# Common down-projection LoRA folded into the wo transposes through PSUM accumulation, with the set-up groups reordered and their banks reassigned

A Trainium2 kernel in raw Bass, reviewed for correctness before it was run.

## The reference

~~~python
import numpy as np
import jax
import jax.numpy as jnp
def _softmax(x, axis=-1):
    return jax.nn.softmax(x, axis=axis)
def _gelu(x):
    return jax.nn.gelu(x, approximate=True)
def _silu(x):
    return jax.nn.silu(x)
def _sigmoid(x):
    return jax.nn.sigmoid(x)
def _layernorm(x, axis=-1, eps=1e-05):
    m = jnp.mean(x, axis=axis, keepdims=True)
    v = jnp.var(x, axis=axis, keepdims=True)
    return (x - m) / jnp.sqrt(v + eps)
def _scatter_add(tgt, idx, src, axis=0):
    return tgt.at[idx].add(src)
def _segment_sum(src, seg, n):
    return jax.ops.segment_sum(src, seg, n)
kernel_name = 'mk_cond_resid_d1_seqx_r4_6250b3'
def setup_inputs(seed: int=0):
    np.random.seed(seed)
    _w = jnp.asarray
    def _rec_inputs():
        import jax
        import jax.numpy as jnp
        _rk = jax.random.key(seed)
        x = -0.0003929 + 0.9999 * jax.random.normal(jax.random.fold_in(_rk, 1), (8, 256, 256), jnp.float32)
        _lenS = 256 - jax.random.randint(jax.random.fold_in(_rk, 7), (8,), 0, max(1, 256 // 4) + 1, jnp.int32)
        _lenS2 = 256 - jax.random.randint(jax.random.fold_in(_rk, 8), (8,), 0, max(1, 256 // 4) + 1, jnp.int32)
        itok_B_0_7 = jax.random.randint(jax.random.fold_in(_rk, 11), (8,), 0, 8, jnp.int32)
        return (x, itok_B_0_7)
    x, itok_B_0_7 = _rec_inputs()
    def _L0_cond_setup():
        import jax, jax.numpy as jnp
        import numpy as np
        B, S, D, F = (32, 128, 256, 1024)
        R_COMMON, R_DOMAIN, E = (16, 16, 8)
        ALPHA = 2.0
        def _expert_lora(x, expert_ids, Wa, Wb):
            Ab = Wa[expert_ids]
            Bb = Wb[expert_ids]
            low = jnp.einsum('bsd,brd->bsr', x, Ab)
            return ALPHA * jnp.einsum('bsr,bor->bso', low, Bb)
        key = jax.random.key(seed)
        ks = jax.random.split(key, 12)
        sd = lambda k, shape: jax.random.normal(k, shape, dtype=jnp.float32) * (1.0 / np.sqrt(shape[-1]))
        return {'hidden_states': jax.random.normal(ks[0], (B, S, D), dtype=jnp.float32), 'expert_ids': jax.random.randint(ks[1], (B,), 0, E, dtype=jnp.int32), 'wi': sd(ks[2], (F, D)), 'wo': sd(ks[3], (D, F)), 'common_wi_a': sd(ks[4], (R_COMMON, D)), 'common_wi_b': sd(ks[5], (F, R_COMMON)), 'common_wo_a': sd(ks[6], (R_COMMON, F)), 'common_wo_b': sd(ks[7], (D, R_COMMON)), 'experts_wi_a': sd(ks[8], (E, R_DOMAIN, D)), 'experts_wi_b': sd(ks[9], (F, R_DOMAIN)) * jnp.ones((E, 1, 1)) * 0.0 + sd(ks[9], (E, F, R_DOMAIN)), 'experts_wo_a': sd(ks[10], (E, R_DOMAIN, F)), 'experts_wo_b': sd(ks[11], (E, D, R_DOMAIN))}
    _L0_cond_all = _L0_cond_setup()
    _L0_cond_in = {k: v for k, v in _L0_cond_all.items() if k in ('wi', 'wo', 'common_wi_a', 'common_wi_b', 'common_wo_a', 'common_wo_b', 'experts_wi_a', 'experts_wi_b', 'experts_wo_a', 'experts_wo_b')}
    del _L0_cond_all
    return {'x': x, 'itok_B_0_7': itok_B_0_7, 'L0_cond_wi': _L0_cond_in['wi'], 'L0_cond_wo': _L0_cond_in['wo'], 'L0_cond_common_wi_a': _L0_cond_in['common_wi_a'], 'L0_cond_common_wi_b': _L0_cond_in['common_wi_b'], 'L0_cond_common_wo_a': _L0_cond_in['common_wo_a'], 'L0_cond_common_wo_b': _L0_cond_in['common_wo_b'], 'L0_cond_experts_wi_a': _L0_cond_in['experts_wi_a'], 'L0_cond_experts_wi_b': _L0_cond_in['experts_wi_b'], 'L0_cond_experts_wo_a': _L0_cond_in['experts_wo_a'], 'L0_cond_experts_wo_b': _L0_cond_in['experts_wo_b']}
def reference(x, itok_B_0_7, L0_cond_wi, L0_cond_wo, L0_cond_common_wi_a, L0_cond_common_wi_b, L0_cond_common_wo_a, L0_cond_common_wo_b, L0_cond_experts_wi_a, L0_cond_experts_wi_b, L0_cond_experts_wo_a, L0_cond_experts_wo_b):
    import jax
    import jax.numpy as jnp
    def _L0_cond_ref(hidden_states, expert_ids, wi, wo, common_wi_a, common_wi_b, common_wo_a, common_wo_b, experts_wi_a, experts_wi_b, experts_wo_a, experts_wo_b):
        import jax, jax.numpy as jnp
        import numpy as np
        B, S, D, F = (32, 128, 256, 1024)
        R_COMMON, R_DOMAIN, E = (16, 16, 8)
        ALPHA = 2.0
        def _expert_lora(x, expert_ids, Wa, Wb):
            Ab = Wa[expert_ids]
            Bb = Wb[expert_ids]
            low = jnp.einsum('bsd,brd->bsr', x, Ab)
            return ALPHA * jnp.einsum('bsr,bor->bso', low, Bb)
        x = hidden_states
        hidden_i = jnp.einsum('bsd,fd->bsf', x, wi)
        hidden_i += ALPHA * jnp.einsum('bsr,fr->bsf', jnp.einsum('bsd,rd->bsr', x, common_wi_a), common_wi_b)
        hidden_i += _expert_lora(x, expert_ids, experts_wi_a, experts_wi_b)
        hidden_i = jax.nn.relu(hidden_i)
        hidden_o = jnp.einsum('bsf,df->bsd', hidden_i, wo)
        hidden_o += ALPHA * jnp.einsum('bsr,dr->bsd', jnp.einsum('bsf,rf->bsr', hidden_i, common_wo_a), common_wo_b)
        hidden_o += _expert_lora(hidden_i, expert_ids, experts_wo_a, experts_wo_b)
        return hidden_o
    x = x + _L0_cond_ref(x, itok_B_0_7, L0_cond_wi, L0_cond_wo, L0_cond_common_wi_a, L0_cond_common_wi_b, L0_cond_common_wo_a, L0_cond_common_wo_b, L0_cond_experts_wi_a, L0_cond_experts_wi_b, L0_cond_experts_wo_a, L0_cond_experts_wo_b)
    return x
_drawn_inputs = setup_inputs
def setup_inputs(seed=0):
    import zlib
    import numpy as np
    out = dict(_drawn_inputs(seed))
    spreads = {}
    factors = {}
    for name, (base, spread) in spreads.items():
        noise = np.random.default_rng([zlib.crc32(name.encode()), seed]).standard_normal(out[name].shape)
        drawn = base * np.exp(spread * noise) if base else spread * noise
        out[name] = jnp.asarray(drawn.astype(out[name].dtype))
    for name, factor in factors.items():
        out[name] = (out[name] * factor).astype(out[name].dtype)
    return out
~~~

## The kernel before

This version passed the check below.

~~~python
from contextlib import ExitStack
import concourse.bass as bass
from concourse import mybir
F32 = mybir.dt.float32
F32R = mybir.dt.float32r
I32 = mybir.dt.int32
ALU = mybir.AluOpType
ACT = mybir.ActivationFunctionType
HI, LO = 0, 1
ALPHA = 2.0
def conditional_ffn(nc, x, ids, wi, wo, c_wi_a, c_wi_b, c_wo_a, c_wo_b, e_wi_a, e_wi_b, e_wo_a, e_wo_b, out):
    P = 128
    B, S, D = x.shape
    F = wi.shape[0]
    E, R, _ = e_wi_a.shape
    KD = D // P
    MF = F // P
    PAIR = 2
    T = PAIR * S
    TT = T // P
    STEPS = B // PAIR
    ER = E * R
    BLK = 2 * R
    KL = 3 * R
    WIN = D + R
    WC = R + D + R
    BANK = 512
    WARM_UP = 16
    PB = BANK // P
    assert ER == P and T == BANK and STEPS * PAIR == B and 4 * BLK == P and 2 * R == 32
    B_PART, B_LO, LOW_LO = [HI, LO, HI, HI], BLK, 2 * BLK
    BO_PART, BO_LO, TL_LO = [LO, HI, HI], 0, 2 * R
    WIN_AT = [0, R]
    OUT_AT = [R, 0]
    RANK_AT = [0, D]
    xv = x.rearrange("b s d -> (b s) d").rearrange("(q t p) d -> q p t d", p=P, t=TT)
    ov = out.rearrange("b s d -> (b s) d").rearrange("(q t p) d -> q t p d", p=P, t=TT)
    bi_parts = nc.dram_tensor("bi_parts", [2, ER, F], F32, kind="Internal").ap()
    bo_parts = nc.dram_tensor("bo_parts", [2, ER, D], F32, kind="Internal").ap()
    with ExitStack() as ctx:
        def sb(name, shape, dt=F32):
            return ctx.enter_context(nc.sbuf_tensor(name, shape, dt))
        def sem(name):
            return ctx.enter_context(nc.semaphore(name))
        bank_h = [ctx.enter_context(nc.psum_tensor(f"bank_h{i}", [P, BANK], F32)) for i in range(4)]
        bank_o = [ctx.enter_context(nc.psum_tensor(f"bank_o{i}", [P, BANK], F32)) for i in range(2)]
        bank_x = [ctx.enter_context(nc.psum_tensor(f"bank_x{i}", [P, BANK], F32)) for i in range(2)]
        out_bank = [bank_h[0], bank_h[1], bank_o[0], bank_o[1]]
        tl_bank = [bank_h[2], bank_h[3], bank_h[2], bank_h[3]]
        ident = sb("ident", [P, P])
        warm = sb("warm", [P, 2])
        idt = sb("idt", [1, B], I32)
        wi_nat = sb("wi_nat", [P, MF, D])
        wo_nat = sb("wo_nat", [P, KD, F])
        ai_nat = sb("ai_nat", [ER, D])
        aic_nat = sb("aic_nat", [R, D])
        ao_nat = sb("ao_nat", [ER, F])
        aoc_nat = sb("aoc_nat", [KL, F])
        bi_raw = sb("bi_raw", [P, E, MF * R])
        bi_nat = sb("bi_nat", [P, MF, ER])
        bic_nat = sb("bic_nat", [P, MF, R])
        bo_raw = sb("bo_raw", [P, E, KD * R])
        bo_nat = sb("bo_nat", [P, KD, ER])
        boc_nat = sb("boc_nat", [P, KD, R])
        bi0_raw = sb("bi0_raw", [P, PAIR, MF, R])
        bi0_nat = sb("bi0_nat", [P, PAIR, MF, P])
        bo0_raw = sb("bo0_raw", [P, PAIR, KD, R])
        bo0_nat = sb("bo0_nat", [P, PAIR, KD, KL])
        boc0_nat = sb("boc0_nat", [P, KD, KL])
        wiT = [sb(f"wiT{s}", [P, KD, F], F32R) for s in (HI, LO)]
        aiT = [sb(f"aiT{s}", [P, KD * ER + KD * R], F32R) for s in (HI, LO)]
        aoT = [sb(f"aoT{s}", [P, MF, ER], F32R) for s in (HI, LO)]
        biT = [sb(f"biT{s}", [ER, F], F32R) for s in (HI, LO)]
        boT = [sb(f"boT{s}", [ER, D], F32R) for s in (HI, LO)]
        aoc_stack = sb("aoc_stack", [KL, F], F32R)
        boc_stack = sb("boc_stack", [KL, D], F32R)
        wcat = [sb(f"wcat{s}", [P, MF, WC], F32R) for s in (HI, LO)]
        ai_stack = sb("ai_stack", [P, PAIR, KD, P], F32R)
        bi_stack = sb("bi_stack", [P, PAIR, F], F32R)
        bo_stack = sb("bo_stack", [KL, PAIR, D], F32R)
        x_nat = sb("x_nat", [P, TT, D])
        x_res = sb("x_res", [P, TT, D])
        xT = [sb(f"xT{s}", [P, KD, T], F32R) for s in (HI, LO)]
        low_stack = sb("low_stack", [P, T], F32R)
        hid = [sb(f"hid{s}", [P, MF, T], F32R) for s in (HI, LO)]
        lo_sb = [sb(f"lo_sb{i}", [P, P // R, R]) for i in range(2)]
        lo_stack = [sb(f"lo_stack{i}", [KL, P], F32R) for i in range(2)]
        o_sb = sb("o_sb", [P, TT, D])
        ids_in, x_in = sem("ids_in"), sem("x_in")
        wi_in = [sem(f"wi_in{i}") for i in range(2)]
        wo_in, ai_in, ao_in, bi_in, bo_in = (sem(n) for n in ("wo_in", "ai_in", "ao_in", "bi_in", "bo_in"))
        bi0_in = [sem(f"bi0_in{b}") for b in range(PAIR)]
        bo0_in, bic_in, boc_in, aoc_in = (sem(n) for n in ("bo0_in", "bic_in", "boc_in", "aoc_in"))
        ident_zero, ident_ready = sem("ident_zero"), sem("ident_ready")
        nat_ready, bi0_common = sem("nat_ready"), sem("bi0_common")
        bi0_expert = [sem(f"bi0_expert{b}") for b in range(PAIR)]
        warm_ready = sem("warm_ready")
        wt_done, wt_hi, wt_out = sem("wt_done"), sem("wt_hi"), sem("wt_out")
        aoc_hi, aoc_lo = sem("aoc_hi"), sem("aoc_lo")
        common_ready = sem("common_ready")
        parts_out = sem("parts_out")
        ai_ready, ao_ready = sem("ai_ready"), [sem(f"ao_ready{b}") for b in range(PAIR)]
        bi_loaded, bo_loaded = sem("bi_loaded"), [sem(f"bo_loaded{b}") for b in range(PAIR)]
        res_ready = sem("res_ready")
        xt_done, xt_hi, xt_lo = sem("xt_done"), sem("xt_hi"), sem("xt_lo")
        low_done, low_hi, low_lo = sem("low_done"), sem("low_hi"), sem("low_lo")
        up_done, hid_hi, hid_lo = sem("up_done"), sem("hid_hi"), sem("hid_lo")
        main_done, lo_copied = sem("main_done"), sem("lo_copied")
        tl_done, tl_hi, tl_lo = sem("tl_done"), sem("tl_hi"), sem("tl_lo")
        fin_done, added, stored = sem("fin_done"), sem("added"), sem("stored")
        def group(name, bank, wait, tiles=(), products=(), hi=(), lo=(), add=()):
            return dict(name=name, bank=bank, wait=wait, tiles=tiles, products=products, hi=hi, lo=lo, add=add)
        def scatter(ap, n, at=0):
            def view(t):
                return t.rearrange("n (p j) -> n j p", j=n)[:, at:at + PB, :]
            return view(ap)
        def g_wi(k, half, bank):
            tiles = [(bank[:, i * P:(i + 1) * P], wi_nat[:, half * PB + i, k * P:(k + 1) * P]) for i in range(PB)]
            to = [wiT[s][:, k, half * BANK:(half + 1) * BANK] for s in (HI, LO)]
            return group(f"wi{k}{half}", bank, [(wi_in[half], 16)], tiles, hi=[(to[HI], bank[:, :], None)],
                         lo=[(to[LO], bank[:, :], to[HI], None)])
        def g_ai(bank):
            n = KD * ER + KD * R
            tiles = [(bank[:, k * ER:(k + 1) * ER], ai_nat[:, k * P:(k + 1) * P]) for k in range(KD)]
            tiles += [(bank[:, KD * ER + k * R:KD * ER + (k + 1) * R], aic_nat[:, k * P:(k + 1) * P]) for k in range(KD)]
            return group("ai", bank, [(ai_in, 32)], tiles, hi=[(aiT[HI][:, :], bank[:, 0:n], None)],
                         lo=[(aiT[LO][:, :], bank[:, 0:n], aiT[HI][:, :], None)])
        def g_bi0(b, half, bank):
            tiles = [(bank[:, i * P:(i + 1) * P], bi0_nat[:, b, half * PB + i, :]) for i in range(PB)]
            def rows(ap, at, n):
                return scatter(ap[at:at + n, b, :], MF, half * PB)
            src = bank[:, :].rearrange("n (j p) -> n j p", p=P)
            return group(f"bi0{b}{half}", bank, [(bi0_expert[b], 1), (bi0_common, b + 1)], tiles, hi=[(rows(bi_stack, 0, P), src, None)],
                         lo=[(rows(bi_stack, B_LO, BLK), src[B_LO:B_LO + BLK], rows(bi_stack, B_LO, BLK), None)])
        def columns_pk(ap):
            return ap.rearrange("n (p k) -> n k p", k=KD)
        def g_bo0(bank):
            tiles = [(bank[0:KL, (b * KD + k) * P:(b * KD + k + 1) * P], bo0_nat[:, b, k, :])
                     for b in range(PAIR) for k in range(KD)]
            hi, lo = [], []
            for b in range(PAIR):
                src = bank[0:KL, b * KD * P:(b + 1) * KD * P].rearrange("n (k p) -> n k p", p=P)
                lo_rows = columns_pk(bo_stack[BO_LO:BO_LO + R, b, :])
                hi.append((columns_pk(bo_stack[:, b, :]), src, None))
                lo.append((lo_rows, src[BO_LO:BO_LO + R], lo_rows, None))
            return group("bo0", bank, [(nat_ready, 1)], tiles, hi=hi, lo=lo)
        def g_boc(bank):
            tiles = [(bank[0:KL, k * P:(k + 1) * P], boc0_nat[:, k, :]) for k in range(KD)]
            src = bank[0:KL, 0:KD * P].rearrange("n (k p) -> n k p", p=P)
            lo_rows = columns_pk(boc_stack[BO_LO:BO_LO + R, :])
            return group("boc", bank, [(nat_ready, 1)], tiles, hi=[(columns_pk(boc_stack[:, :]), src, ALPHA)],
                         lo=[(lo_rows, src[BO_LO:BO_LO + R], lo_rows, ALPHA)])
        def g_fold(k, half, bank):
            f = slice(half * BANK, (half + 1) * BANK)
            wait = [(aoc_lo, 1), (wt_out, OUT["boc"])] if (k, half) == (0, 0) else []
            return group(f"fold{k}{half}", bank, wait,
                         products=[(bank[:, :], boc_stack[:, k * P:(k + 1) * P], aoc_stack[:, f])],
                         add=[(wo_nat[:, k, f], bank[:, :])])
        def g_wo(i, bank):
            tiles = [(bank[:, (jj * KD + k) * P:(jj * KD + k + 1) * P], wo_nat[:, k, (2 * i + jj) * P:(2 * i + jj + 1) * P])
                     for jj in range(2) for k in range(KD)]
            to = [wcat[s][:, 2 * i:2 * i + 2, R:R + D] for s in (HI, LO)]
            src = bank[:, :].rearrange("p (j d) -> p j d", d=D)
            return group(f"wo{i}", bank, [(wt_out, OUT["fold11"])] if i == 0 else [], tiles,
                         hi=[(to[HI], src, None)], lo=[(to[LO], src, to[HI], None)])
        def g_ao(half, bank):
            tiles = [(bank[:, i * ER:(i + 1) * ER], ao_nat[:, (half * PB + i) * P:(half * PB + i + 1) * P]) for i in range(PB)]
            to = [aoT[s][:, half * PB:(half + 1) * PB, :] for s in (HI, LO)]
            src = bank[:, :].rearrange("p (j n) -> p j n", n=ER)
            return group(f"ao{half}", bank, [(ao_in, 16)], tiles, hi=[(to[HI], src, None)],
                         lo=[(to[LO], src, to[HI], None)])
        def g_bi(half, bank):
            tiles = [(bank[:, i * P:(i + 1) * P], bi_nat[:, half * PB + i, :]) for i in range(PB)]
            src = bank[:, :].rearrange("n (j p) -> n j p", p=P)
            to = [scatter(biT[s][:, :], MF, half * PB) for s in (HI, LO)]
            return group(f"bi{half}", bank, [(nat_ready, 2)], tiles, hi=[(to[HI], src, None)],
                         lo=[(to[LO], src, to[HI], None)])
        def g_bo(bank):
            tiles = [(bank[:, k * P:(k + 1) * P], bo_nat[:, k, :]) for k in range(KD)]
            src = bank[:, 0:KD * P].rearrange("n (k p) -> n k p", p=P)
            to = [columns_pk(boT[s][:, :]) for s in (HI, LO)]
            return group("bo", bank, [(nat_ready, 3)], tiles, hi=[(to[HI], src, None)],
                         lo=[(to[LO], src, to[HI], None)])
        ORDER = ["wi00", "wi10", "wi01", "wi11", "ai", "bi000", "bi001", "bi010", "bi011", "bo0", "boc",
                 "ao0", "ao1", "fold00", "fold01", "fold10", "fold11", "wo0", "wo1", "wo2", "wo3", "bo", "bi0", "bi1"]
        OUT = {name: n + 1 for n, name in enumerate(ORDER)}
        HIS = {name: n + 1 for n, name in enumerate(x for x in ORDER if not x.startswith("fold"))}
        o0, o1, x0, x1 = bank_o[0], bank_o[1], bank_x[0], bank_x[1]
        G = {g["name"]: g for g in (
            g_wi(0, 0, bank_h[0]), g_wi(1, 0, bank_h[1]), g_wi(0, 1, bank_h[2]), g_wi(1, 1, bank_h[3]),
            g_ai(o0), g_bi0(0, 0, o1), g_bi0(0, 1, x1), g_bi0(1, 0, o0), g_bi0(1, 1, o1), g_bo0(x1), g_boc(o0),
            g_ao(0, o1), g_ao(1, x1), g_fold(0, 0, x0), g_fold(0, 1, o0), g_fold(1, 0, o1), g_fold(1, 1, x1),
            g_wo(0, x0), g_wo(1, o0), g_wo(2, o1), g_wo(3, x1), g_bo(x0), g_bi(0, o0), g_bi(1, o1))}
        before, last_in = {}, {}
        for name in ORDER:
            key = G[name]["bank"].name
            before[name] = last_in.get(key)
            last_in[key] = name
        FIRST = ["wi00", "wi10", "wi01", "wi11", "ai", ("main", 0), "bi000", "bi001", ("main", 1), ("low",),
                 "bi010", "bi011", ("main", 2), "bo0", ("main", 3), ("lora", 0), ("lora", 1), "boc", "ao0", "ao1",
                 ("main", 4), ("lora", 2), ("lora", 3), "fold00", "fold01", ("main", 5), ("lora", 4), "fold10",
                 "fold11", ("main", 6), ("lora", 5), "wo0", "wo1", ("main", 7), ("lora", 6), "wo2", "wo3",
                 ("lora", 7), "bo", "bi0", "bi1"]
        def spread(copy, to, src, blocks, every=R, at=0):
            to = to.rearrange("p j (i c) -> p j i c", c=every)[:, :, :, at:at + R]
            return copy(to, src.unsqueeze(2).broadcast_to([P, src.shape[1], blocks, R]))
        def spread_ai(copy, b, at, src):
            hi, lo = (src(s).bitcast(F32) for s in (HI, LO))
            spread(copy, ai_stack[:, b, :, 0:3 * BLK], hi, 3, BLK, at)
            return copy(ai_stack[:, b, :, 3 * BLK + at:3 * BLK + at + R], lo)
        block = ctx.enter_context(nc.Block())
        @block.sync
        def _(sp):
            sp.dma_start(idt[:, :], ids.rearrange("(o n) -> o n", o=1)).then_inc(ids_in, 16)
            sp.dma_start(wi_nat[:, 0:MF // 2, :], wi.rearrange("(j p) d -> p j d", p=P)[:, 0:MF // 2, :]).then_inc(wi_in[0], 16)
            sp.wait_ge(ids_in, 16)
            first = [sp.value_load(idt[0:1, b:b + 1], min_val=0, max_val=E - 1) for b in range(PAIR)]
            sp.dma_start(ai_nat[:, :], e_wi_a.rearrange("e r d -> (e r) d")).then_inc(ai_in, 16)
            sp.dma_start(aic_nat[:, :], c_wi_a).then_inc(ai_in, 16)
            sp.dma_start(bic_nat[:, :, :], c_wi_b.rearrange("(p j) r -> p j r", p=P)).then_inc(bic_in, 16)
            for b in range(PAIR):
                sp.dma_start(bi0_raw[:, b, :, :], e_wi_b[bass.ds(first[b], 1), :, :].rearrange("o (p j) r -> (o p) j r", p=P)
                             ).then_inc(bi0_in[b], 16)
            for b in range(PAIR):
                sp.dma_start(bo0_raw[:, b, :, :], e_wo_b[bass.ds(first[b], 1), :, :].rearrange("o (p k) r -> (o p) k r", p=P)
                             ).then_inc(bo0_in, 16)
            sp.dma_start(boc_nat[:, :, :], c_wo_b.rearrange("(p k) r -> p k r", p=P)).then_inc(boc_in, 16)
            for i in range(3):
                sp.dma_start(aoc_nat[i * R:(i + 1) * R, :], c_wo_a).then_inc(aoc_in, 16)
            sp.dma_start(wo_nat[:, :, :], wo.rearrange("(k p) f -> p k f", p=P)).then_inc(wo_in, 16)
            sp.dma_start(ao_nat[:, :], e_wo_a.rearrange("e r f -> (e r) f")).then_inc(ao_in, 16)
            sp.dma_start(bi_raw[:, :, :], e_wi_b.rearrange("e (p j) r -> p e (j r)", p=P)).then_inc(bi_in, 16)
            sp.dma_start(bo_raw[:, :, :], e_wo_b.rearrange("e (p k) r -> p e (k r)", p=P)).then_inc(bo_in, 16)
            def expert_rows(step):
                rows = []
                for b in range(PAIR):
                    e = sp.value_load(idt[0:1, bass.ds(step * PAIR + b, 1)], min_val=0, max_val=E - 1)
                    rows.append(sp.snap(e * R))
                return rows
            def load_bi(rows):
                for b in range(PAIR):
                    for i, s in enumerate(B_PART):
                        sp.dma_start(bi_stack[i * BLK:i * BLK + R, b, :].bitcast(F32),
                                     bi_parts[s, bass.ds(rows[b], R), :]).then_inc(bi_loaded, 16)
            def load_bo(rows, b):
                for i, s in enumerate(BO_PART):
                    at = i * R
                    sp.dma_start(bo_stack[at:at + R, b, :].bitcast(F32),
                                 bo_parts[s, bass.ds(rows[b], R), :]).then_inc(bo_loaded[b], 16)
            def store(step, t):
                sp.wait_ge(added, step * TT + t + 1)
                sp.dma_start(ov[step, t] if isinstance(step, int) else ov[bass.ds(step, 1), t, :, :].rearrange("o p d -> (o p) d"),
                             o_sb[:, t, :]).then_inc(stored, 16)
            with sp.Fori(0, STEPS - 1) as q:
                rows = expert_rows(q + 1)
                sp.wait_ge(res_ready, q + 1)
                sp.wait_ge(xt_done, (q + 1) * KD)
                sp.dma_start(x_nat[:, :, :], xv[bass.ds(q + 1, 1), :, :, :].rearrange("o p t d -> (o p) t d")).then_inc(x_in, 16)
                sp.wait_ge(up_done, (q + 1) * MF)
                sp.wait_ge(parts_out, 64)
                load_bi(rows)
                store(q, 0)
                store(q, 1)
                sp.wait_ge(fin_done, q * TT + 2)
                load_bo(rows, 0)
                store(q, 2)
                store(q, 3)
                sp.wait_ge(fin_done, q * TT + 4)
                load_bo(rows, 1)
            for t in range(TT):
                store(STEPS - 1, t)
            sp.wait_ge(stored, STEPS * TT * 16)
        @block.gpsimd
        def _(pool):
            nc.gpsimd.memset(warm[:, :], 0.0).then_inc(warm_ready, 1)
            nc.gpsimd.memset(ident[:, :], 0.0).then_inc(ident_zero, 1)
            pool.wait_ge(ident_zero, 1)
            nc.gpsimd.affine_select(out=ident[:, :], in_=ident[:, :], compare_op=ALU.not_equal, fill=1.0, base=0,
                                    pattern=[[-1, P]], channel_multiplier=1).then_inc(ident_ready, 1)
            def experts(step):
                return [pool.value_load(idt[0:1, bass.ds(step * PAIR + b, 1)], min_val=0, max_val=E - 1)
                        for b in range(PAIR)]
            def copy_ai(at):
                for b in range(PAIR):
                    last = spread_ai(nc.gpsimd.tensor_copy, b, 0, lambda s: aiT[s][:, 0:KD * ER].rearrange("p (k n) -> p k n", k=KD)[
                        :, :, bass.ds(at[b], R)])
                last.then_inc(ai_ready, 1)
            def copy_ao(at, b):
                to = [0, R + D][b]
                for s in (HI, LO):
                    last = nc.gpsimd.tensor_copy(wcat[s][:, :, to:to + R], aoT[s][:, :, bass.ds(at[b], R)].bitcast(F32))
                last.then_inc(ao_ready[b], 1)
            pool.wait_ge(bi0_in[0], 16)
            spread(nc.gpsimd.tensor_copy, bi0_nat[:, 0, :, :], bi0_raw[:, 0, :, :], 4, BLK).then_inc(bi0_expert[0], 1)
            pool.wait_ge(ids_in, 16)
            at = [pool.snap(e * R) for e in experts(0)]
            pool.wait_ge(wt_out, OUT["ai"])
            copy_ai(at)
            pool.wait_ge(bo0_in, 32)
            pool.wait_ge(boc_in, 16)
            for b in range(PAIR):
                spread(nc.gpsimd.tensor_copy, bo0_nat[:, b, :, :], bo0_raw[:, b, :, :], 3)
            spread(nc.gpsimd.tensor_copy, boc0_nat[:, :, :], boc_nat[:, :, :], 3).then_inc(nat_ready, 1)
            pool.wait_ge(bi_in, 16)
            nc.gpsimd.tensor_copy(bi_nat[:, :, :].rearrange("p j (e r) -> p j e r", r=R),
                                  bi_raw[:, :, :].rearrange("p e (j r) -> p j e r", r=R)).then_inc(nat_ready, 1)
            pool.wait_ge(bo_in, 16)
            nc.gpsimd.tensor_copy(bo_nat[:, :, :].rearrange("p k (e r) -> p k e r", r=R),
                                  bo_raw[:, :, :].rearrange("p e (k r) -> p k e r", r=R)).then_inc(nat_ready, 1)
            pool.wait_ge(wt_out, OUT["ao1"])
            for b in range(PAIR):
                copy_ao(at, b)
            with pool.Fori(0, STEPS - 1) as q:
                at = [pool.snap(e * R) for e in experts(q + 1)]
                pool.wait_ge(low_done, q + 1)
                copy_ai(at)
                pool.wait_ge(main_done, q * TT + 2)
                copy_ao(at, 0)
                pool.wait_ge(main_done, q * TT + 4)
                copy_ao(at, 1)
        @block.scalar
        def _(act):
            act.dma_start(x_nat[:, :, :], xv[0]).then_inc(x_in, 16)
            act.dma_start(wi_nat[:, MF // 2:, :], wi.rearrange("(j p) d -> p j d", p=P)[:, MF // 2:, :]).then_inc(wi_in[1], 16)
            act.wait_ge(warm_ready, 1)
            nc.scalar.copy(warm[:, 1:2], warm[:, 0:1])
            def group_hi(name):
                g = G[name]
                if g["hi"]:
                    act.wait_ge(wt_done, OUT[name])
                    for out_, src, scale in g["hi"]:
                        last = nc.scalar.copy(out_, src) if scale is None else nc.scalar.mul(out_, src, scale)
                    last.then_inc(wt_hi, 1)
            def x_hi(step):
                for k in range(KD):
                    act.wait_ge(xt_done, step * KD + k + 1)
                    nc.scalar.copy(xT[HI][:, k, :], bank_x[k][:, :]).then_inc(xt_hi, 1)
            def lowi_hi(step):
                act.wait_ge(low_done, step + 1)
                nc.scalar.mul(low_stack[:, :], bank_x[0][:, :], ALPHA).then_inc(low_hi, 1)
            def hidden_hi(step, m):
                act.wait_ge(up_done, step * MF + m + 1)
                nc.scalar.activation(hid[HI][:, m, :], bank_h[m % 4][:, :], ACT.Relu).then_inc(hid_hi, 1)
            def low_copy(step, t):
                act.wait_ge(main_done, step * TT + t + 1)
                at = RANK_AT[t // (TT // PAIR)]
                ranks = out_bank[t][:, at:at + R]
                nc.scalar.copy(lo_sb[t % 2][:, :, :], ranks.unsqueeze(1).broadcast_to([P, P // R, R])).then_inc(lo_copied, 1)
            def tl_part(step, t):
                act.wait_ge(tl_done, step * TT + t + 1)
                nc.scalar.mul(lo_stack[t % 2][:, :], tl_bank[t][0:KL, 0:P], ALPHA).then_inc(tl_hi, 1)
            def down(step, more):
                low_copy(step, 0)
                tl_part(step, 0)
                if more:
                    x_hi(step + 1)
                low_copy(step, 1)
                tl_part(step, 1)
                low_copy(step, 2)
                low_copy(step, 3)
                tl_part(step, 2)
                tl_part(step, 3)
                if more:
                    lowi_hi(step + 1)
            x_hi(0)
            for what in FIRST:
                if isinstance(what, str):
                    group_hi(what)
                    if what == "ai":
                        act.wait_ge(wt_out, OUT["ai"])
                        for b in range(PAIR):
                            last = spread_ai(nc.scalar.copy, b, R,
                                             lambda s: aiT[s][:, KD * ER:].rearrange("p (k n) -> p k n", k=KD))
                        last.then_inc(common_ready, 1)
                        act.wait_ge(bi0_in[1], 16)
                        spread(nc.scalar.copy, bi0_nat[:, 1, :, :], bi0_raw[:, 1, :, :], 4, BLK).then_inc(bi0_expert[1], 1)
                    if what == "boc":
                        act.wait_ge(aoc_in, 3 * 16)
                        nc.scalar.copy(aoc_stack[:, :], aoc_nat[:, :]).then_inc(aoc_hi, 1)
                elif what[0] == "low":
                    lowi_hi(0)
                elif what[0] == "lora":
                    hidden_hi(0, what[1])
            act.wait_ge(wt_out, OUT["bo"])
            for s in (HI, LO):
                act.dma_start(bo_parts[s], boT[s][:, :].bitcast(F32)).then_inc(parts_out, 16)
            act.wait_ge(wt_out, OUT["bi1"])
            for s in (HI, LO):
                act.dma_start(bi_parts[s], biT[s][:, :].bitcast(F32)).then_inc(parts_out, 16)
            with act.Fori(0, STEPS - 1) as q:
                down(q, True)
                for m in range(MF):
                    hidden_hi(q + 1, m)
            down(STEPS - 1, False)
        @block.vector
        def _(dve):
            def lo_part(out_, src, scale, hi):
                op = ALU.max if scale is None else ALU.mult
                return nc.vector.scalar_tensor_tensor(out=out_, in0=src, scalar=0.0 if scale is None else scale,
                                                      in1=hi.bitcast(F32), op0=op, op1=ALU.subtract)
            def group_out(name):
                g = G[name]
                if g["add"]:
                    dve.wait_ge(wt_done, OUT[name])
                    dve.wait_ge(wo_in, 16)
                    for part, src in g["add"]:
                        last = nc.vector.tensor_tensor(part, src, part, ALU.add)
                else:
                    dve.wait_ge(wt_hi, HIS[name])
                    for out_, src, hi, scale in g["lo"]:
                        last = (nc.vector.tensor_tensor(out_, src, hi.bitcast(F32), ALU.subtract) if scale is None
                                else lo_part(out_, src, scale, hi))
                last.then_inc(wt_out, 1)
            def x_lo(step):
                for k in range(KD):
                    dve.wait_ge(xt_hi, step * KD + k + 1)
                    nc.vector.tensor_tensor(xT[LO][:, k, :], bank_x[k][:, :], xT[HI][:, k, :].bitcast(F32),
                                            ALU.subtract).then_inc(xt_lo, 1)
            def keep_x(step):
                dve.wait_ge(x_in, (step + 1) * 16)
                if not isinstance(step, int):
                    dve.wait_ge(added, step * TT)
                nc.vector.tensor_copy(x_res[:, :, :], x_nat[:, :, :]).then_inc(res_ready, 1)
            def lowi_lo(step):
                dve.wait_ge(low_hi, step + 1)
                rows = low_stack[LOW_LO:LOW_LO + BLK, :]
                lo_part(rows, bank_x[0][LOW_LO:LOW_LO + BLK, :], ALPHA, rows).then_inc(low_lo, 1)
            def hidden_lo(step, m):
                dve.wait_ge(hid_hi, step * MF + m + 1)
                lo_part(hid[LO][:, m, :], bank_h[m % 4][:, :], None, hid[HI][:, m, :]).then_inc(hid_lo, 1)
            def tl_lo_part(step, t):
                dve.wait_ge(tl_hi, step * TT + t + 1)
                rows = lo_stack[t % 2][TL_LO:KL, :]
                lo_part(rows, tl_bank[t][TL_LO:KL, 0:P], ALPHA, rows).then_inc(tl_lo, 1)
            def add(step, t):
                b = t // (TT // PAIR)
                dve.wait_ge(fin_done, step * TT + t + 1)
                if t == 0:
                    dve.wait_ge(res_ready, step + 1)
                    dve.wait_ge(stored, step * TT * 16)
                nc.vector.tensor_tensor(o_sb[:, t, :], out_bank[t][:, OUT_AT[b]:OUT_AT[b] + D], x_res[:, t, :],
                                        ALU.add).then_inc(added, 1)
            def down(step, more):
                tl_lo_part(step, 0)
                if more:
                    x_lo(step + 1)
                add(step, 0)
                tl_lo_part(step, 1)
                add(step, 1)
                tl_lo_part(step, 2)
                tl_lo_part(step, 3)
                add(step, 2)
                add(step, 3)
                if more:
                    lowi_lo(step + 1)
                    keep_x(step + 1)
            x_lo(0)
            for what in FIRST:
                if isinstance(what, str):
                    group_out(what)
                    if what == "wi11":
                        dve.wait_ge(bic_in, 16)
                        for b in range(PAIR):
                            spread(nc.vector.tensor_copy, bi0_nat[:, b, :, :], bic_nat[:, :, :], 4, BLK, R).then_inc(bi0_common, 1)
                    if what == "boc":
                        dve.wait_ge(aoc_hi, 1)
                        rows = aoc_stack[TL_LO:KL, :]
                        nc.vector.tensor_tensor(rows, aoc_nat[TL_LO:KL, :], rows.bitcast(F32), ALU.subtract).then_inc(aoc_lo, 1)
                elif what[0] == "low":
                    lowi_lo(0)
                elif what[0] == "lora":
                    hidden_lo(0, what[1])
                    if what[1] == 3:
                        keep_x(0)
            with dve.Fori(0, STEPS - 1) as q:
                down(q, True)
                for m in range(MF):
                    hidden_lo(q + 1, m)
            down(STEPS - 1, False)
        @block.tensor
        def _(pe):
            def run_group(name):
                g = G[name]
                for s, v in g["wait"]:
                    pe.wait_ge(s, v)
                if before[name]:
                    pe.wait_ge(wt_out, OUT[before[name]])
                for dst, src in g["tiles"]:
                    last = nc.tensor.transpose(dst, src, ident[0:src.shape[0], 0:src.shape[0]])
                for dst, lhsT, rhs in g["products"]:
                    last = nc.tensor.matmul(dst, lhsT, rhs, start=True, stop=True)
                last.then_inc(wt_done, 1)
            def transpose_x(step):
                pe.wait_ge(x_in, (step + 1) * 16)
                for k in range(KD):
                    for t in range(TT):
                        last = nc.tensor.transpose(bank_x[k][:, t * P:(t + 1) * P], x_nat[:, t, k * P:(k + 1) * P],
                                                   ident[:, :])
                    last.then_inc(xt_done, 1)
            def low_in(step, b):
                if b == 0:
                    pe.wait_ge(xt_lo, (step + 1) * KD)
                    pe.wait_ge(ai_ready, step + 1)
                cols = slice(b * S, (b + 1) * S)
                for k in range(KD):
                    for s in (HI, LO):
                        last = nc.tensor.matmul(bank_x[0][:, cols], ai_stack[:, b, k, :], xT[s][:, k, cols],
                                                start=(k == 0 and s == HI), stop=(k == KD - 1 and s == LO))
                if b == PAIR - 1:
                    last.then_inc(low_done, 1)
            def up_main(step, m):
                if m >= 4:
                    pe.wait_ge(hid_lo, step * MF + m - 3)
                f = slice(m * P, (m + 1) * P)
                for i, (k, sw, sx) in enumerate((k, sw, sx) for k in range(KD)
                                                for sw, sx in ((HI, HI), (HI, LO), (LO, HI))):
                    nc.tensor.matmul(bank_h[m % 4][:, :], wiT[sw][:, k, f], xT[sx][:, k, :], start=(i == 0), stop=False)
            def up_lora(step, m):
                if m == 0:
                    pe.wait_ge(low_lo, step + 1)
                    if isinstance(step, int):
                        pe.wait_ge(wt_out, OUT["bi011"])
                    else:
                        pe.wait_ge(bi_loaded, step * PAIR * 4 * 16)
                for b in range(PAIR):
                    cols = slice(b * S, (b + 1) * S)
                    last = nc.tensor.matmul(bank_h[m % 4][:, cols], bi_stack[:, b, m * P:(m + 1) * P],
                                            low_stack[:, cols], start=False, stop=(b == PAIR - 1))
                last.then_inc(up_done, 1)
            def up(step):
                for m in range(MF + 1):
                    if m < MF:
                        up_main(step, m)
                    if m > 0:
                        up_lora(step, m - 1)
            def first_up():
                for what in FIRST:
                    if isinstance(what, str):
                        if what == "bi001":
                            pe.wait_ge(xt_lo, KD)
                        if what == "fold00":
                            pe.wait_ge(low_lo, 1)
                        run_group(what)
                    elif what[0] == "low":
                        pe.wait_ge(common_ready, 1)
                        low_in(0, 0)
                        low_in(0, 1)
                    elif what[0] == "lora":
                        up_lora(0, what[1])
                    else:
                        m = what[1]
                        if m == 0:
                            pe.wait_ge(xt_lo, KD)
                            pe.wait_ge(wt_out, OUT["wi10"])
                        if m == 2:
                            pe.wait_ge(wt_out, OUT["wi11"])
                        up_main(0, m)
            def main(step, t):
                b = t // (TT // PAIR)
                tok = slice(t * P, (t + 1) * P)
                win = slice(WIN_AT[b], WIN_AT[b] + WIN)
                if t % (TT // PAIR) == 0:
                    pe.wait_ge(ao_ready[b], step + 1)
                if t == 1:
                    pe.wait_ge(hid_lo, step * MF + 6)
                if t == 2:
                    pe.wait_ge(wt_out, OUT["bi1"])
                    pe.wait_ge(added, step * TT)
                for m in range(MF):
                    if t == 0:
                        pe.wait_ge(hid_lo, step * MF + max(m + 1, 5))
                    for i, (sh, sw) in enumerate(((HI, HI), (HI, LO), (LO, HI))):
                        last = nc.tensor.matmul(out_bank[t][:, 0:WIN], hid[sh][:, m, tok], wcat[sw][:, m, win],
                                                start=(m == 0 and i == 0), stop=(m == MF - 1 and i == 2))
                last.then_inc(main_done, 1)
            def turn_low(step, t):
                pe.wait_ge(lo_copied, step * TT + t + 1)
                if t < 2:
                    pe.wait_ge(hid_lo, step * MF + 7 + t)
                nc.tensor.transpose(tl_bank[t][:, 0:P], lo_sb[t % 2][:, :, :].rearrange("p i r -> p (i r)"),
                                    ident[:, :]).then_inc(tl_done, 1)
            def fin(step, t):
                b = t // (TT // PAIR)
                pe.wait_ge(tl_lo, step * TT + t + 1)
                if t % (TT // PAIR) == 0:
                    pe.wait_ge(bo_loaded[b], step * 3 * 16)
                nc.tensor.matmul(out_bank[t][:, OUT_AT[b]:OUT_AT[b] + D], lo_stack[t % 2][:, :], bo_stack[:, b, :],
                                 start=False, stop=True, skip_group_check=True).then_inc(fin_done, 1)
            def down(step, more):
                main(step, 0)
                main(step, 1)
                turn_low(step, 0)
                if more:
                    transpose_x(step + 1)
                main(step, 2)
                fin(step, 0)
                turn_low(step, 1)
                main(step, 3)
                fin(step, 1)
                turn_low(step, 2)
                if more:
                    low_in(step + 1, 0)
                turn_low(step, 3)
                if more:
                    low_in(step + 1, 1)
                fin(step, 2)
                fin(step, 3)
            pe.wait_ge(ident_ready, 1)
            for _ in range(WARM_UP):
                nc.tensor.transpose(bank_h[0][:, 0:P], ident[:, :], ident[:, :])
            transpose_x(0)
            first_up()
            pe.wait_ge(wt_out, OUT["wo3"])
            with pe.Fori(0, STEPS - 1) as q:
                down(q, True)
                up(q + 1)
            down(STEPS - 1, False)
_INS = ["x", "itok_B_0_7", "L0_cond_wi", "L0_cond_wo", "L0_cond_common_wi_a", "L0_cond_common_wi_b",
        "L0_cond_common_wo_a", "L0_cond_common_wo_b", "L0_cond_experts_wi_a", "L0_cond_experts_wi_b",
        "L0_cond_experts_wo_a", "L0_cond_experts_wo_b"]
def kernel(**inputs):
    import numpy as np
    import concourse.bacc as bacc
    from concourse.bass_utils import run_bass_kernel_spmd
    nc = bacc.Bacc("TRN2", target_bir_lowering=False, num_devices=1)
    arrays, args = {}, []
    for name in _INS:
        a = np.ascontiguousarray(inputs[name])
        arrays[f"in_{name}"] = a
        args.append(nc.dram_tensor(f"in_{name}", a.shape, mybir.dt.from_np(a.dtype), kind="ExternalInput").ap())
    args.append(nc.dram_tensor("out_0", inputs["x"].shape, F32, kind="ExternalOutput").ap())
    conditional_ffn(nc, *args)
    result = run_bass_kernel_spmd(nc, [arrays], core_ids=[0])
    return result.results[0]["out_0"]
~~~

## The change

The common low-rank update of wo was computed in four fold groups, added into `wo_nat` by the Vector engine, and only then transposed. This version transposes the raw `wo` tiles into a PSUM bank and accumulates the product of `aoc_stack` and `boc_stack` on top of them in the same accumulation group, so the four fold groups and their Vector adds disappear. Set-up transposes now go through `matmul(..., is_transpose=True)` with one start per bank and one stop per group. The remaining groups are spread over the four free banks in a new order, and the first copy of x into `x_res` moves later in the Vector stream.

~~~diff
--- before.py
+++ after.py
@@ -107,10 +107,10 @@
         up_done, hid_hi, hid_lo = sem("up_done"), sem("hid_hi"), sem("hid_lo")
         main_done, lo_copied = sem("main_done"), sem("lo_copied")
         tl_done, tl_hi, tl_lo = sem("tl_done"), sem("tl_hi"), sem("tl_lo")
         fin_done, added, stored = sem("fin_done"), sem("added"), sem("stored")
-        def group(name, bank, wait, tiles=(), products=(), hi=(), lo=(), add=()):
-            return dict(name=name, bank=bank, wait=wait, tiles=tiles, products=products, hi=hi, lo=lo, add=add)
+        def group(name, bank, wait, tiles=(), products=(), hi=(), lo=()):
+            return dict(name=name, bank=bank, wait=wait, tiles=tiles, products=products, hi=hi, lo=lo)
         def scatter(ap, n, at=0):
             def view(t):
                 return t.rearrange("n (p j) -> n j p", j=n)[:, at:at + PB, :]
             return view(ap)
@@ -149,20 +149,16 @@
             src = bank[0:KL, 0:KD * P].rearrange("n (k p) -> n k p", p=P)
             lo_rows = columns_pk(boc_stack[BO_LO:BO_LO + R, :])
             return group("boc", bank, [(nat_ready, 1)], tiles, hi=[(columns_pk(boc_stack[:, :]), src, ALPHA)],
                          lo=[(lo_rows, src[BO_LO:BO_LO + R], lo_rows, ALPHA)])
-        def g_fold(k, half, bank):
-            f = slice(half * BANK, (half + 1) * BANK)
-            wait = [(aoc_lo, 1), (wt_out, OUT["boc"])] if (k, half) == (0, 0) else []
-            return group(f"fold{k}{half}", bank, wait,
-                         products=[(bank[:, :], boc_stack[:, k * P:(k + 1) * P], aoc_stack[:, f])],
-                         add=[(wo_nat[:, k, f], bank[:, :])])
         def g_wo(i, bank):
             tiles = [(bank[:, (jj * KD + k) * P:(jj * KD + k + 1) * P], wo_nat[:, k, (2 * i + jj) * P:(2 * i + jj + 1) * P])
                      for jj in range(2) for k in range(KD)]
             to = [wcat[s][:, 2 * i:2 * i + 2, R:R + D] for s in (HI, LO)]
             src = bank[:, :].rearrange("p (j d) -> p j d", d=D)
-            return group(f"wo{i}", bank, [(wt_out, OUT["fold11"])] if i == 0 else [], tiles,
+            products = [(bank[:, jj * D:(jj + 1) * D], aoc_stack[:, (2 * i + jj) * P:(2 * i + jj + 1) * P], boc_stack[:, :])
+                        for jj in range(2)]
+            return group(f"wo{i}", bank, [(wo_in, 16), (aoc_lo, 1), (wt_out, OUT["boc"])], tiles, products,
                          hi=[(to[HI], src, None)], lo=[(to[LO], src, to[HI], None)])
         def g_ao(half, bank):
             tiles = [(bank[:, i * ER:(i + 1) * ER], ao_nat[:, (half * PB + i) * P:(half * PB + i + 1) * P]) for i in range(PB)]
             to = [aoT[s][:, half * PB:(half + 1) * PB, :] for s in (HI, LO)]
@@ -181,27 +177,25 @@
             to = [columns_pk(boT[s][:, :]) for s in (HI, LO)]
             return group("bo", bank, [(nat_ready, 3)], tiles, hi=[(to[HI], src, None)],
                          lo=[(to[LO], src, to[HI], None)])
         ORDER = ["wi00", "wi10", "wi01", "wi11", "ai", "bi000", "bi001", "bi010", "bi011", "bo0", "boc",
-                 "ao0", "ao1", "fold00", "fold01", "fold10", "fold11", "wo0", "wo1", "wo2", "wo3", "bo", "bi0", "bi1"]
+                 "wo0", "wo1", "ao0", "ao1", "wo2", "wo3", "bo", "bi0", "bi1"]
         OUT = {name: n + 1 for n, name in enumerate(ORDER)}
-        HIS = {name: n + 1 for n, name in enumerate(x for x in ORDER if not x.startswith("fold"))}
         o0, o1, x0, x1 = bank_o[0], bank_o[1], bank_x[0], bank_x[1]
         G = {g["name"]: g for g in (
             g_wi(0, 0, bank_h[0]), g_wi(1, 0, bank_h[1]), g_wi(0, 1, bank_h[2]), g_wi(1, 1, bank_h[3]),
             g_ai(o0), g_bi0(0, 0, o1), g_bi0(0, 1, x1), g_bi0(1, 0, o0), g_bi0(1, 1, o1), g_bo0(x1), g_boc(o0),
-            g_ao(0, o1), g_ao(1, x1), g_fold(0, 0, x0), g_fold(0, 1, o0), g_fold(1, 0, o1), g_fold(1, 1, x1),
-            g_wo(0, x0), g_wo(1, o0), g_wo(2, o1), g_wo(3, x1), g_bo(x0), g_bi(0, o0), g_bi(1, o1))}
+            g_wo(0, x0), g_wo(1, o1), g_ao(0, x1), g_ao(1, o0), g_wo(2, x0), g_wo(3, o1), g_bo(x1), g_bi(0, o0),
+            g_bi(1, x0))}
         before, last_in = {}, {}
         for name in ORDER:
             key = G[name]["bank"].name
             before[name] = last_in.get(key)
             last_in[key] = name
         FIRST = ["wi00", "wi10", "wi01", "wi11", "ai", ("main", 0), "bi000", "bi001", ("main", 1), ("low",),
-                 "bi010", "bi011", ("main", 2), "bo0", ("main", 3), ("lora", 0), ("lora", 1), "boc", "ao0", "ao1",
-                 ("main", 4), ("lora", 2), ("lora", 3), "fold00", "fold01", ("main", 5), ("lora", 4), "fold10",
-                 "fold11", ("main", 6), ("lora", 5), "wo0", "wo1", ("main", 7), ("lora", 6), "wo2", "wo3",
-                 ("lora", 7), "bo", "bi0", "bi1"]
+                 "bi010", "bi011", ("main", 2), "bo0", ("main", 3), ("lora", 0), ("lora", 1), "boc",
+                 ("main", 4), ("lora", 2), ("lora", 3), "wo0", "wo1", ("main", 5), ("lora", 4), "ao0", "ao1",
+                 ("main", 6), ("lora", 5), "wo2", "wo3", ("main", 7), ("lora", 6), "bo", "bi0", ("lora", 7), "bi1"]
         def spread(copy, to, src, blocks, every=R, at=0):
             to = to.rearrange("p j (i c) -> p j i c", c=every)[:, :, :, at:at + R]
             return copy(to, src.unsqueeze(2).broadcast_to([P, src.shape[1], blocks, R]))
         def spread_ai(copy, b, at, src):
@@ -325,13 +319,12 @@
             act.wait_ge(warm_ready, 1)
             nc.scalar.copy(warm[:, 1:2], warm[:, 0:1])
             def group_hi(name):
                 g = G[name]
-                if g["hi"]:
-                    act.wait_ge(wt_done, OUT[name])
-                    for out_, src, scale in g["hi"]:
-                        last = nc.scalar.copy(out_, src) if scale is None else nc.scalar.mul(out_, src, scale)
-                    last.then_inc(wt_hi, 1)
+                act.wait_ge(wt_done, OUT[name])
+                for out_, src, scale in g["hi"]:
+                    last = nc.scalar.copy(out_, src) if scale is None else nc.scalar.mul(out_, src, scale)
+                last.then_inc(wt_hi, 1)
             def x_hi(step):
                 for k in range(KD):
                     act.wait_ge(xt_done, step * KD + k + 1)
                     nc.scalar.copy(xT[HI][:, k, :], bank_x[k][:, :]).then_inc(xt_hi, 1)
@@ -399,18 +392,12 @@
                 return nc.vector.scalar_tensor_tensor(out=out_, in0=src, scalar=0.0 if scale is None else scale,
                                                       in1=hi.bitcast(F32), op0=op, op1=ALU.subtract)
             def group_out(name):
                 g = G[name]
-                if g["add"]:
-                    dve.wait_ge(wt_done, OUT[name])
-                    dve.wait_ge(wo_in, 16)
-                    for part, src in g["add"]:
-                        last = nc.vector.tensor_tensor(part, src, part, ALU.add)
-                else:
-                    dve.wait_ge(wt_hi, HIS[name])
-                    for out_, src, hi, scale in g["lo"]:
-                        last = (nc.vector.tensor_tensor(out_, src, hi.bitcast(F32), ALU.subtract) if scale is None
-                                else lo_part(out_, src, scale, hi))
+                dve.wait_ge(wt_hi, OUT[name])
+                for out_, src, hi, scale in g["lo"]:
+                    last = (nc.vector.tensor_tensor(out_, src, hi.bitcast(F32), ALU.subtract) if scale is None
+                            else lo_part(out_, src, scale, hi))
                 last.then_inc(wt_out, 1)
             def x_lo(step):
                 for k in range(KD):
                     dve.wait_ge(xt_hi, step * KD + k + 1)
@@ -469,9 +456,9 @@
                 elif what[0] == "low":
                     lowi_lo(0)
                 elif what[0] == "lora":
                     hidden_lo(0, what[1])
-                    if what[1] == 3:
+                    if what[1] == 6:
                         keep_x(0)
             with dve.Fori(0, STEPS - 1) as q:
                 down(q, True)
                 for m in range(MF):
@@ -484,12 +471,13 @@
                 for s, v in g["wait"]:
                     pe.wait_ge(s, v)
                 if before[name]:
                     pe.wait_ge(wt_out, OUT[before[name]])
-                for dst, src in g["tiles"]:
-                    last = nc.tensor.transpose(dst, src, ident[0:src.shape[0], 0:src.shape[0]])
-                for dst, lhsT, rhs in g["products"]:
-                    last = nc.tensor.matmul(dst, lhsT, rhs, start=True, stop=True)
+                for i, (dst, src) in enumerate(g["tiles"]):
+                    last = nc.tensor.matmul(dst, src, ident[0:src.shape[0], 0:src.shape[0]], is_transpose=True,
+                                            start=(i == 0), stop=(not g["products"] and i == len(g["tiles"]) - 1))
+                for i, (dst, lhsT, rhs) in enumerate(g["products"]):
+                    last = nc.tensor.matmul(dst, lhsT, rhs, start=False, stop=(i == len(g["products"]) - 1))
                 last.then_inc(wt_done, 1)
             def transpose_x(step):
                 pe.wait_ge(x_in, (step + 1) * 16)
                 for k in range(KD):
@@ -537,9 +525,9 @@
                 for what in FIRST:
                     if isinstance(what, str):
                         if what == "bi001":
                             pe.wait_ge(xt_lo, KD)
-                        if what == "fold00":
+                        if what == "wo0":
                             pe.wait_ge(low_lo, 1)
                         run_group(what)
                     elif what[0] == "low":
                         pe.wait_ge(common_ready, 1)
~~~

## The check

The check is the build for the chip, then a run in the instruction-level simulator with its race detector on. The run must end, and the outputs must be finite and agree with the reference within bounds. The ways it can end:

A. it passes
B. a data race: two accesses to the same memory (SBUF, PSUM or DRAM) that nothing orders, a PSUM bank conflict among them
C. a semaphore race: a wait that different increments can meet, or an increment or clear that is not ordered with a wait and can change what the wait sees
D. deadlock or hang: instructions wait on each other for ever, whether the build finds the cycle, the simulator stops, or the run times out
E. NaN or inf turns up in an output or on the way
F. wrong values: finite, but they differ from the reference by more than the check allows
G. a read of memory that was never written or still holds another tile's data, or an access out of bounds
H. the build refuses the kernel: no space, an operand or instruction that the hardware rules do not allow, or a check of the builder such as low-precision accumulation
I. the chip stops the program with an error

## The review, before the run

**Accumulation onto transposes (highest risk).** In `run_group` only tile 0 has `start=True`, so the bank's written bits are cleared once. Tiles 1 to 3 write disjoint columns whose bits are clear, so they overwrite. The Trainium skill's PSUM page says an fp32 transpose sets the bits on its outputs, unlike 1- and 2-byte ones. Everything transposed here is F32, so the `start=False` products should add. Had every tile kept its own start, only the last tile's columns would have accumulated.

The remaining doubt is the group check, because tiles 1 to 3 are `start=False` on columns that tile 0 did not write. The passing version closes a 512-column `up_main` group with a stop on 256 columns in `up_lora`. That suggests tracking by bank rather than by element.

**Operand order.** `matmul(dst, src, ident)` computes src.T @ ident. Shapes hold for `aic_nat`: [16,128] against ident [16,16] gives [128,16].

**Layout of the product.** The transposes put wo[k·128+p, f] at column jj·256+k·128+p, which is natural d order. `boc_stack` is written through `columns_pk`, also natural d. The product `aoc_stack[:, f].T @ boc_stack` is [128 f, 256 d] and lands on the same columns. Row pairing is HI·LO, HI·HI, LO·HI, and ALPHA is already in `boc_stack`. Safe.

**Inputs of the wo groups.** `wo_in` ≥ 16 is now waited on by PE itself. `aoc_lo` ≥ 1 follows `aoc_hi`, and `wt_out` ≥ 11 (boc) follows `wt_hi`. So both ACT and DVE writes are ordered. `wo_nat` is no longer rewritten by DVE.

**Semaphore counts.** ORDER has 20 names, and the strings in FIRST follow the same order. Each group now has both hi and lo, so `wt_done`, `wt_hi` and `wt_out` all run 1 to 20. Replacing HIS by OUT is exact.

**Bank reuse during set-up.**
- x0: wo0, wo2, bi1. wo0 waits `low_lo` ≥ 1, after both readers of the low-rank bank. wo2 waits 12 and bi1 waits 16.
- o1: bi000, bi011, wo1, wo3. wo1 waits 9 and wo3 waits 13.
- x1: bi001, bo0, ao0, bo. bi001 waits `xt_lo`, ao0 waits 10 and bo waits 14.
- o0: ai, bi010, boc, ao1, bi0. ao1 waits 11 and bi0 waits 15.

**Hand-over to the loop.** bi1 now sits in x0 and bo in x1, and `transpose_x(1)` rewrites both before the `OUT["bi1"]` wait in `main(step, 2)`. The preceding `turn_low(0, 0)` waits `lo_copied` ≥ 1. ACT issues that copy only after `act.wait_ge(wt_out, OUT["bi1"])`, so all readers are finished. The old version relied on the same chain for bo in x0. main 2 and 3 use o0 and o1 after `wt_out` 20. main 0 and 1 use h0 and h1 after `hid_lo` 5 and 6. Safe.

**wcat.** ACT and DVE write columns R to R+D, while Pool writes the outer 16-column strips. PE waits `wt_out` 17 and `ao_ready`.

**Deadlock.** main 4 to 7 wait `hid_lo` 1 to 4, produced by lora 0 to 3, which come earlier in all three streams. bo and bi0 wait `nat_ready` 3 and 2. Pool reaches those without needing anything later than ai and the loads. Placing bi0 before lora 7 only delays it.

**keep_x at lora 6.** SP reloads `x_nat` only after `res_ready` ≥ 1 and `xt_done` ≥ 2. PE needs that load only in `down`. No cycle, and no overwrite before the copy.

**Numerics.** The fp32 transpose is exact and the product adds in fp32 PSUM before the HI/LO split. This is equivalent to the old add.

**Least trusted place:** the mixed group in `run_group`, where transposes with `start=False` are followed by float32r products in the same bank.

A 0.82, B 0.04, C 0.01, D 0.02, E 0.01, F 0.05, G 0.01, H 0.04, I 0.00

Forecast: A.

## The result

The version passed the check.

## An earlier try

An earlier version of this change gave wrong values:

~~~text
output 0 (8, 256, 256): relative error 2.812e-01 (under 2e-2 is asked for); farthest at (2, 175, 50): -6.240447044372559 for 5.088660717010498
~~~

From that version to this one:

~~~diff
--- before.py
+++ after.py
@@ -472,10 +472,11 @@
                     pe.wait_ge(s, v)
                 if before[name]:
                     pe.wait_ge(wt_out, OUT[before[name]])
-                for dst, src in g["tiles"]:
-                    last = nc.tensor.transpose(dst, src, ident[0:src.shape[0], 0:src.shape[0]])
-                for dst, lhsT, rhs in g["products"]:
-                    last = nc.tensor.matmul(dst, lhsT, rhs, start=False, stop=True, skip_group_check=True)
+                for i, (dst, src) in enumerate(g["tiles"]):
+                    last = nc.tensor.matmul(dst, src, ident[0:src.shape[0], 0:src.shape[0]], is_transpose=True,
+                                            start=(i == 0), stop=(not g["products"] and i == len(g["tiles"]) - 1))
+                for i, (dst, lhsT, rhs) in enumerate(g["products"]):
+                    last = nc.tensor.matmul(dst, lhsT, rhs, start=False, stop=(i == len(g["products"]) - 1))
                 last.then_inc(wt_done, 1)
             def transpose_x(step):
                 pe.wait_ge(x_in, (step + 1) * 16)
~~~

## Which parts matter

Each of these was run through the same check:

- the change without its part at lines 111 to 112 (from `def group(name, bank, wait, tiles=(), products=(), hi=(), lo=(), add=(`) of the kernel before: passed the check
- the change without its part at lines 488 to 541 (from `for dst, src in g["tiles"]:`) of the kernel before: gave wrong values ("output 0 (8, 256, 256): relative error 3.273e-01 (under 2e-2 is asked for); farthest at (0, 91, 200): 4.134778022766113 for 15.959689140319824")

## Why

**Accumulating onto the transposes.** A wo group puts four 128-column transposes into one 512-column bank. It then adds two 256-column products with `start=False`. A product adds only where the written bit is set, and a start on an output of 128 partitions, as here, clears the bits of the whole bank. Now `start=(i == 0)` clears once. Tiles 1 to 3 then find clear bits in their own columns, overwrite them and set them. When the products arrive, all 512 columns are marked written, so both products add.

The earlier try supports this. It differs only in `run_group`, where every tile went through `nc.tensor.transpose(...)` and the products had `start=False, stop=True, skip_group_check=True`. Its result was wrong by 2.812e-01. The flags inside `transpose` are not printed. If each call starts its own group, only the last tile's bits survive, and the products overwrite three of the four tiles of `wo`.

The run without lines 488 to 541 restores `start=True` on the products. They then overwrite all four tiles, and the error is 3.273e-01. If the lost tiles contribute equally and independently, losing three of four should give √(3/4) ≈ 0.866 of the larger error. The observed ratio is 0.859, which supports this reading. That run also undid the `low_lo` line for wo0, and the two effects were not run apart. The wait `(wt_out, OUT["boc"])` still stood there, and DVE issues `lowi_lo(0)` before boc's output.

**Place of the product.** Tile (jj, k) fills columns jj·256 + k·128 onward. The product of `aoc_stack` and `boc_stack` fills jj·256 to jj·256 + 255 in natural d order. A swap of the two operands would give the wrong orientation (not run).

**Inputs.** wo0 waits on `[(wo_in, 16), (aoc_lo, 1), (wt_out, OUT["boc"])]`. These cover the load of `wo` and the last writes of both stacks. DVE no longer writes `wo_nat`.

**Counts.** ORDER has 20 names, FIRST holds them in the same order, and every group has a hi and a lo part. `wt_done`, `wt_hi` and `wt_out` therefore all run from 1 to 20, and `dve.wait_ge(wt_hi, OUT[name])` is the right value. A group without a hi part would leave `last` unset in `group_hi`, so the build would stop there (not run).

**Banks.** `before` makes each group wait for the previous group in its bank: wo2 for 12, bi1 for 16, wo3 for 13, bo for 14, ao1 for 11, bi0 for 15. wo0 is the first group in x0 and waits on `low_lo`.

**Hand-over to the loop.** bi1 uses x0, and the first `transpose_x` in `down` rewrites x0. In PE order `turn_low(step, 0)` comes first and waits for `lo_copied`. ACT makes that copy only after `act.wait_ge(wt_out, OUT["bi1"])`. Without that wait the bank could be rewritten under bi1's readers (not run).

**Parts without effect.** Keeping the `add=()` parameter of `group` passed, so that line is clean-up. The later `keep_x(0)`, the new group order and the new banks were not run separately.

**Not settled.** No run shows whether the group check tracks accumulation groups by bank or by element. The pass shows only that it accepts this form.

## On a chip

The simulator follows the written bits, and the Trainium skill's PSUM page says that on trn2 an fp32 transpose set the bits on its own outputs, while 1- and 2-byte transposes clear the bank's bits whatever their flag. The page does not say whether an fp32 transpose without a start leaves the bits of the other columns alone, which the wo groups need. Nothing shown ran on a chip.

## The review in hindsight

The forecast of A was right, and the review named the deciding place as the one to trust least. The step that decided it was "In `run_group` only tile 0 has `start=True`, so the bank's written bits are cleared once." Its counterfactual, "Had every tile kept its own start, only the last tile's columns would have accumulated," fits the earlier try's wrong values.

One inference was weak. The review used the `up_main` and `up_lora` groups to suggest that groups are tracked by bank. There the first matmul starts all 512 columns, so that code never puts `start=False` on columns the start did not write. The precedent did not cover the new case, and the review left only a small chance for H on it. The pass shows that the form is accepted, but not why.

The bank and semaphore tables match the code when recounted, including the chain through `lo_copied` that frees x0 and x1.

## What to carry to other kernels

When products are to add onto several pieces laid side by side in one PSUM bank, let only the first piece carry the start, and check that it writes every 32-partition quadrant that the other pieces write. A start clears the written bits of the whole bank on the quadrants it writes, so per-piece starts on the same quadrants make a later accumulating matmul overwrite all but the last piece. Check also which dtype a transpose writes, because the PSUM page of the Trainium skill gives 1- and 2-byte transposes different bit behaviour from fp32. The failure can be silent: both bad flag patterns run here ended normally with wrong values, the earlier try with `skip_group_check=True` on its products.
